# A change to a kernel

A Trainium2 kernel in raw Bass. Each change is traced through the code before it is run; then its result is given, and at the end why.

## The inputs

The reference program's inputs, by name, type and shape:

~~~text
r_ds_input: float32 [2048, 13]
r_sp_input: int32 [2048, 26]
L0_rec_emb_tables: float32 [26, 12500, 32]
L0_rec_lin_tables: float32 [26, 12500, 1]
L0_rec_lin_w: float32 [1, 13]
L0_rec_lin_b: float32 [1]
L0_rec_w1: float32 [256, 45]
L0_rec_b1: float32 [256]
L0_rec_w2: float32 [128, 256]
L0_rec_b2: float32 [128]
L0_rec_fw: float32 [1, 128]
L0_rec_fb: float32 [1]
~~~

## The kernel

This version passes the check below. Parts that the changes do not touch are left out, as marked.

~~~python
import itertools
import concourse.bass as bass
from concourse import mybir
from contextlib import ExitStack
def build_deep_fm(nc, cats, dense_rows, dense_cols, first, sparse, cols, table, tabs, w1x, w2t, b2c, fwc, linw, out):
    fp32 = mybir.dt.float32
    bf16 = mybir.dt.bfloat16
    fp16 = mybir.dt.float16
    f32r = mybir.dt.float32r
    i32 = mybir.dt.int32
    ALU = mybir.AluOpType
    ACT = mybir.ActivationFunctionType
    AX = mybir.AxisListType
    P = 128
    X, B = w1x.shape[0], dense_rows.shape[1]
    TILES = B // P
    F = sparse.shape[1] // TILES
    ROWS = table.shape[0] // F
    CATS = cats
    APART_BY = (ROWS - CATS) // 127
    W = table.shape[1]
    E = W - 1
    H1 = w1x.shape[1]
    H2 = w2t.shape[1]
    HC = H1 // P
    MMF = tabs.shape[0]
    J, CHUNKS = 14, 7
    CS = J * W
    TW = CHUNKS * CS
    assert tabs.shape[2] == TW
    TB = 4
    N = TB * P
    BLOCKS = TILES // TB
    SUMMED = MMF - 1
    A0, B0 = 2 * TB, TILES - 2
    PEF = [MMF if A0 <= t < A0 + TB or t >= B0 else SUMMED for t in range(TILES)]
    GF = [F - PEF[t] for t in range(TILES)]
    GMAX = max(GF)
    SQ, SUM, BOTH = slice(0, E), slice(E, 2 * E), slice(E, E + W)
    LIN = slice(2 * E, 2 * E + 1)
    X_PAIRS, X_LIN, X_DENSE = slice(0, E), slice(E, W), slice(W, X)
    X_SQ, X_END, X_LAST_LIN = slice(2 * E, 3 * E), slice(0, 3 * E), slice(3 * E, 3 * E + 1)
    X_GAP = slice(E, 2 * E)
    V = E + W
    D = linw.shape[1]
    RING = 4
    SLOTS = 3 * CHUNKS
    R = MMF * TILES
    FIRST_ACT = 2
    SINGLE = 5
    def casts_until(f, k):
        return CHUNKS * f + (k + 1 if f < MMF - 1 else min(k, SINGLE) + 1)
    MUL, SHIFT = 293, 12
    assert all(h * MUL >> SHIFT == h // J for h in range(J * CHUNKS))
    JOBS = [(f, b * TB) for f in range(SUMMED) for b in range(BLOCKS)] + [(SUMMED, A0), (SUMMED, B0)]
    NJ = len(JOBS)
    SIZE = [TB] * (NJ - 1) + [2]
    PAIR = [sum(SIZE[:j]) // 2 for j in range(NJ)]
    PAIRS = sum(SIZE) // 2
    CANDS = 3
    DVE_GATES = [3, 2, 2, 2, 2] + [3] * (NJ - 9) + [2] * 4
    ACT_GATES = [CHUNKS - n for n in DVE_GATES]
    DVE_UNTIL = [sum(DVE_GATES[:j]) for j in range(NJ + 1)]
    ACT_UNTIL = [sum(ACT_GATES[:j]) for j in range(NJ + 1)]
    FIRST_OF = [min(j for j, (g, t) in enumerate(JOBS) if g == f) for f in range(MMF)]
    SUMMED_OF = [JOBS.index((SUMMED - 1, b * TB)) for b in range(BLOCKS)]
    APART = [t for t in range(TILES) if PEF[t] > SUMMED]
    CHUNK_AT = {(FIRST_OF[f - 1] + c // 2, c % 2): [(f, c)] for f in range(1, MMF - 1) for c in range(CHUNKS)}
    CHUNK_AT[0, 1][:0] = CHUNK_AT.pop((0, 0))
    LAST_AT = {(FIRST_OF[MMF - 2] + c // 4, c % 4): c for c in range(SINGLE)}
    LAST_CAST = FIRST_OF[MMF - 2] + 2
    TILE_AT = {2 * t + 2: t for t in range(TILES - 5)}
    TILE_AT[NJ - 7] = TILES - 5
    TILE_IN = {NJ - 4: TILES - 4, NJ - 3: TILES - 3}
    LAST = TILES - 1
    SPLIT = GF[LAST] - 5
    END_PARTS = [range(SPLIT, GF[LAST] - 2), range(GF[LAST] - 2, GF[LAST] - 1), range(GF[LAST] - 1, GF[LAST])]
    def gathered_until(t):
        return 16 * sum(GF[u] for u in range(t % RING, t + 1, RING))
    def codes_until(j):
        return 16 * (j // 3 + (j % 3 == 2))
    TURN, L1A, L1B, L2, L3 = range(5)
    AT = {(0, 6): TURN, (1, 6): L1A, (2, 2): L1B, (3, 0): L2, (3, 5): L3}
    GROUPS = [range(0, TB), range(TB, 2 * TB), range(B0 - 2, B0), range(A0, A0 + TB), range(B0, B0 + 1), range(B0 + 1, TILES)]
    PAIR_G, A_G, E_G, F_G = range(2, 6)
    HIDDEN = {SUMMED_OF[0] + 2: 0, SUMMED_OF[1] + 2: 1}
    AT_A = {(2, 3): TURN, (2, 6): L1A, (3, 1): L1B, (3, 4): L2}
    HALVES = (0, 4)
    AHEAD = 400
    LET_OF = [[30, 30, 30, 440, 40, 40, 40, 340]] + [[135, 101] * TB] * (NJ - 5) + [[175] * 8, [175] * 8, [150] * 8, [280] * 4]
    LET = [0] + list(itertools.accumulate(itertools.chain.from_iterable(LET_OF)))
    assert len(LET) == 1 + sum(SIZE) * len(HALVES)
    assert AHEAD + LET[-1] > 100 * sum(GF)
    def begun_until(n):
        return min(h for h in range(len(LET)) if AHEAD + LET[h] > 100 * n)
    COLS = [slice(g[0] % TB * P, g[-1] % TB * P + P) for g in GROUPS]
    SAMPLES = [slice(g[0] * P, g[-1] * P + P) for g in GROUPS]
    codes_dram = nc.dram_tensor("codes_dram", (R, P), fp16).ap()
    ctx = ExitStack()
    with ctx:
        def sb(name, shape, dt=fp32):
            return ctx.enter_context(nc.sbuf_tensor(name, shape, dt))
        def pb(name, shape, dt=fp32):
            return ctx.enter_context(nc.psum_tensor(name, shape, dt))
        def sem(name):
            return ctx.enter_context(nc.semaphore(name))
        field_base = sb("field_base", [P, F], i32)
        last_row_i = sb("last_row_i", [P, 1], i32)
        last_row = sb("last_row", [P, 1])
        first_raw = sb("first_raw", [P, F + TILES], i32)
        first_wrap = sb("first_wrap", [P, F + TILES], i32)
        key_cat = sb("key_cat", [P, TILES], i32)
        key_hi = sb("key_hi", [P, TILES], i32)
        key_lo = sb("key_lo", [P, TILES], i32)
        key_code = sb("key_code", [P, TILES], fp16)
        idx_raw = sb("idx_raw", [P, TILES * F], i32)
        idx_wrap = sb("idx_wrap", [P, TILES * F], i32)
        row_idx = sb("row_idx", [P, TILES * F], i32)
        rows = [sb(f"rows{k}", [P, GMAX * W]) for k in range(RING)]
        squares = sb("squares", [P, GMAX * E])
        sums = sb("sums", [P, 2, V])
        end_rows = sb("end_rows", [P, GF[LAST] - SPLIT, V])
        col_raw = sb("col_raw", [R, P], i32)
        col_wrap = sb("col_wrap", [R, P], i32)
        col_hi = sb("col_hi", [R, P], i32)
        col_code = sb("col_code", [R, P], fp16)
        codes = [sb(f"codes{k}", [P, N], fp16) for k in range(3)]
        distance = sb("distance", [P, max(ACT_GATES), N], bf16)
        gates = sb("gates", [P, SLOTS, N], f32r)
        key_i = sb("key_i", [P, 2, CHUNKS], i32)
# ... lines 131 to 168 left out
        TOTAL = [bank_b, bank_b, bank_b, bank_a, bank_b, bank_b]
# ... lines 170 to 172 left out
        YP = [bank_b, bank_b, bank_b, end[1][:, 1, :], bank_a, bank_a]
# ... lines 174 to 181 left out
        codes_in = [sem(f"codes_in{k}") for k in range(3)]
        made_ids = sem("made_ids")
        made_idle = sem("made_idle")
        made_ident = sem("made_ident")
        consts_made = sem("consts_made")
        idx_step = sem("idx_step")
        idx_set = sem("idx_set")
        col_step = sem("col_step")
        sub_step = sem("sub_step")
        mask_made = sem("mask_made")
        gaps_cleared = sem("gaps_cleared")
        w1_scaled = sem("w1_scaled")
        high_made = sem("high_made")
        high_shown = sem("high_shown")
        low_made = sem("low_made")
        key_spread = sem("key_spread")
        key_copied = sem("key_copied")
        distance_made = sem("distance_made")
        dve_gates = sem("dve_gates")
        act_gates = sem("act_gates")
        half_tile_begun = sem("half_tile_begun")
        half_matched = sem("half_matched")
        first_matched = sem("first_matched")
        dense_summed = sem("dense_summed")
        lin_added = sem("lin_added")
        gates_used = sem("gates_used")
        picked = sem("picked")
        pick_summed = sem("pick_summed")
        picks_squared = sem("picks_squared")
        picks_reduced = sem("picks_reduced")
        last_squared = sem("last_squared")
        gathered = [sem(f"gathered{k}") for k in range(RING)]
        gathered_end = [sem(f"gathered_end{k}") for k in range(3)]
        end_squared = sem("end_squared")
        squared = sem("squared")
        reduced = sem("reduced")
        folded = sem("folded")
        sums_squared = sem("sums_squared")
        lin_copied = sem("lin_copied")
        x_made = sem("x_made")
        h1_done = sem("h1_done")
        h1_made = [sem(f"h1_made{c}") for c in range(HC)]
        h2_done = sem("h2_done")
        h2_made = sem("h2_made")
        y_done = sem("y_done")
        y_summed = sem("y_summed")
        y_made = sem("y_made")
        stored = [sem(f"stored{k}") for k in range(2)]
        block = ctx.enter_context(nc.Block(no_gpsimd_drain=True))
        @block.sync
        def _(sp):
            sp.dma_start(first_raw[:, :], first).then_inc(first_idx_in, 16)
            for c in range(CHUNKS):
                sp.dma_start(stage[:, c * CS:(c + 1) * CS], tabs[0, :, c * CS:(c + 1) * CS]).then_inc(first_in[c], 16)
                if c == 1:
                    sp.dma_start(col_raw[:, :], cols).then_inc(cols_in, 16)
            sp.dma_start(idx_raw[:, :], sparse).then_inc(idx_in, 16)
            sp.wait_ge(gaps_cleared, 2)
            sp.dma_start(xT[X_DENSE, :], dense_rows).then_inc(weights_in, 16)
            sp.dma_start(w1_sb[0:X, :], w1x).then_inc(weights_in, 16)
            sp.dma_start(w2_sb[:, :, :], w2t.rearrange("(c p) n -> p c n", p=P)).then_inc(weights_in, 16)
            sp.dma_start(b2_sb[:, :], b2c).then_inc(weights_in, 16)
            sp.dma_start(fw_sb[:, :], fwc).then_inc(weights_in, 16)
# ... lines 245 to 249 left out
            def load_codes(j):
                f, t = JOBS[j]
                src = codes_dram[f * TILES + t:f * TILES + t + SIZE[j], :].rearrange("t p -> (t p)")
                sp.dma_start(codes[j % 3][:, 0:SIZE[j] * P],
                             src.unsqueeze(0).broadcast_to([P, SIZE[j] * P])).then_inc(codes_in[j % 3], 16)
# ... lines 255 to 260 left out
                    sp.wait_ge(distance_made, ACT_UNTIL[j - 2])
                    if j > 4:
                        sp.wait_ge(key_copied, j - 4)
                    load_codes(j)
            for m in range(len(GROUPS)):
                sp.wait_ge(y_made, m + 1)
                sp.dma_start(out[SAMPLES[m], :].rearrange("n o -> o n"),
                             y_last if m == F_G else y[:, m % 2, COLS[m]]).then_inc(stored[m % 2], 16)
            sp.wait_ge(stored[0], 16 * 3)
            sp.wait_ge(stored[1], 16 * 3)
        @block.gpsimd
        def _(pool):
            pool.iota(field_base[:, :], pattern=[[ROWS, F]], base=0, channel_multiplier=0).then_inc(made_ids, 1)
            pool.iota(last_row_i[:, :], pattern=[[1, 1]], base=CATS - 1, channel_multiplier=APART_BY).then_inc(made_ids, 1)
            pool.iota(key_i[:, 0, :], pattern=[[P, CHUNKS]], base=0, channel_multiplier=1).then_inc(made_ids, 1)
            pool.iota(key_i[:, 1, :], pattern=[[-P, CHUNKS]], base=0, channel_multiplier=-1).then_inc(made_ids, 1)
            pool.iota(sub_i[:, :], pattern=[[1, J]], base=0, channel_multiplier=0).then_inc(made_ids, 1)
            pool.memset(ident[:, :], 0.0).then_inc(made_ident, 1)
            pool.wait_ge(made_ident, 1)
            pool.affine_select(out=ident[:, :], in_=ident[:, :], compare_op=ALU.not_equal, fill=1.0,
                               base=0, pattern=[[-1, P]], channel_multiplier=1).then_inc(made_ident, 1)
            for t in range(TILES):
                if t < 2:
                    pool.wait_ge(idx_set, t + 1)
                if t >= RING:
                    pool.wait_ge(reduced, 2 * (t - RING + 1))
                pool.nop(nofuse=True)
                for g in range(GF[t]):
                    n = sum(GF[:t]) + g
                    if begun_until(n) > 0:
                        pool.wait_ge(half_tile_begun, begun_until(n))
                        pool.nop(nofuse=True)
                    at = t * F + F - GF[t] + g
                    to, landed = rows[t % RING][:, g * W:(g + 1) * W], gathered[t % RING]
                    if t == LAST and g >= SPLIT:
                        to, landed = end_rows[:, g - SPLIT, BOTH], gathered_end[max(0, g - END_PARTS[0][-1])]
                    pool.indirect_dma_start(
                        out=to, out_offset=None, in_=table[:, :],
                        in_offset=bass.IndirectOffsetOnAxis(ap=row_idx[:, at:at + 1], axis=0),
                    ).then_inc(landed, 16)
        @block.vector
        def _(dve):
            def first_rows():
                nc.vector.tensor_scalar(first_wrap[:, :], first_raw[:, :], 0, CATS, ALU.is_lt, ALU.mult).then_inc(key_step, 1)
                dve.wait_ge(key_step, 2)
                nc.vector.scalar_tensor_tensor(first_wrap[:, :], first_raw[:, :], last_row[:, 0:1], first_wrap[:, :], ALU.min,
                                               ALU.add).then_inc(key_step, 1)
                dve.wait_ge(key_step, 3)
                nc.vector.scalar_tensor_tensor(row_idx[:, 0:F], first_wrap[:, 0:F], 0, field_base[:, :], ALU.max,
                                               ALU.add).then_inc(idx_set, 1)
                nc.vector.tensor_scalar(key_cat[:, :], first_wrap[:, F:], 0, CATS - 1, ALU.max, ALU.min).then_inc(key_step, 1)
                dve.wait_ge(key_step, 4)
                nc.vector.tensor_scalar(key_hi[:, :], key_cat[:, :], 7, None, ALU.arith_shift_right).then_inc(key_step, 1)
                nc.vector.tensor_scalar(key_lo[:, :], key_cat[:, :], P - 1, None, ALU.bitwise_and).then_inc(key_step, 1)
                dve.wait_ge(key_step, 6)
                nc.vector.tensor_scalar(key_hi[:, :], key_hi[:, :], MUL, None, ALU.mult).then_inc(key_step, 1)
                dve.wait_ge(key_step, 7)
                nc.vector.tensor_scalar(key_cat[:, :], key_hi[:, :], SHIFT, None, ALU.arith_shift_right).then_inc(key_step, 1)
                dve.wait_ge(key_step, 8)
                nc.vector.scalar_tensor_tensor(key_code[:, :], key_cat[:, :], P, key_lo[:, :], ALU.mult,
                                               ALU.add).then_inc(key_step, 1)
            def other_rows():
                nc.vector.tensor_scalar(idx_wrap[:, :], idx_raw[:, :], 0, CATS, ALU.is_lt, ALU.mult).then_inc(idx_step, 1)
                dve.wait_ge(idx_step, 1)
                nc.vector.scalar_tensor_tensor(idx_wrap[:, :], idx_raw[:, :], last_row[:, 0:1], idx_wrap[:, :], ALU.min,
                                               ALU.add).then_inc(idx_step, 1)
                dve.wait_ge(idx_step, 2)
                nc.vector.scalar_tensor_tensor(
                    row_idx[:, F:].rearrange("p (t f) -> p t f", f=F), idx_wrap[:, F:].rearrange("p (t f) -> p t f", f=F),
                    0, field_base[:, :].unsqueeze(1).broadcast_to([P, TILES - 1, F]), ALU.max, ALU.add).then_inc(idx_set, 1)
            def find_codes(part):
                if part == 0:
# ... lines 333 to 337 left out
                    dve.wait_ge(col_step, 2)
                    nc.vector.tensor_scalar(col_raw[:, :], col_wrap[:, :], 0, None, ALU.max).then_inc(col_step, 1)
                    dve.wait_ge(col_step, 3)
                    nc.vector.tensor_scalar(col_hi[:, :], col_raw[:, :], 7, None, ALU.arith_shift_right).then_inc(col_step, 1)
                else:
                    nc.vector.tensor_scalar(col_wrap[:, :], col_raw[:, :], P - 1, None, ALU.bitwise_and).then_inc(col_step, 1)
                    dve.wait_ge(col_step, 5)
# ... lines 345 to 350 left out
            def find_subs():
                nc.vector.tensor_scalar(sub_hi[:, :].rearrange("p (t f) -> p t f", f=MMF),
                                        idx_wrap[:, :].rearrange("p (t f) -> p t f", f=F)[:, :, 0:MMF], 0, CATS - 1,
                                        ALU.max, ALU.min).then_inc(sub_step, 1)
                dve.wait_ge(sub_step, 1)
                nc.vector.tensor_scalar(sub_hi[:, :], sub_hi[:, :], 7, None, ALU.arith_shift_right).then_inc(sub_step, 1)
# ... lines 357 to 364 left out
            def make_mask(b):
                t = slice(b * TB, (b + 1) * TB)
                c = slice(b * TB * MMF, (b + 1) * TB * MMF)
                nc.vector.tensor_tensor(mask[:, t, :, :].rearrange("p t f s -> p (t f) s"),
                                        sub_of[:, c].unsqueeze(2).broadcast_to([P, TB * MMF, J]),
                                        sub_id[:, :].unsqueeze(1).broadcast_to([P, TB * MMF, J]),
                                        ALU.is_equal).then_inc(mask_made, 1)
            def make_gates(j, k0, k1):
                if j < 2:
                    dve.wait_ge(key_spread, 2 * j + 1)
                else:
                    dve.wait_ge(key_copied, j - 1)
                for k in range(k0, k1):
                    g = j * CHUNKS + k
                    if g >= SLOTS:
                        dve.wait_ge(gates_used, g - SLOTS + 1)
                    nc.vector.tensor_scalar(gates[:, g % SLOTS, 0:SIZE[j] * P], bank_a[:, 0:SIZE[j] * P], key_of[:, k:k + 1], None,
                                            ALU.is_equal).then_inc(dve_gates, 1)
            def low_piece(f, c0, c1):
                dve.wait_ge(high_made, casts_until(f, c1 - 1))
                nc.vector.tensor_tensor(low[f % 2][:, c0:c1, :].rearrange("p c m -> p (c m)"),
                                        stage[:, c0 * CS:c1 * CS],
                                        high[f % 2][:, c0:c1, :].rearrange("p c m -> p (c m)"),
                                        ALU.subtract).then_inc(low_made, 1)
            def low_chunk(f, c):
                dve.wait_ge(high_shown, (f - 1) * CHUNKS + c + 1)
                nc.vector.tensor_tensor(low[f % 2][:, c, :], stage[:, c * CS:(c + 1) * CS], bank_b[:, 0:CS],
                                        ALU.subtract).then_inc(low_made, 1)
            def pick(j, h):
                f, t = JOBS[j][0], JOBS[j][1] + 2 * h
                p = PAIR[j] + h
                if h == 0:
                    dve.wait_ge(half_matched, j + 1)
                else:
                    dve.wait_ge(gates_used, (j + 1) * CHUNKS)
                if p >= 2:
                    dve.wait_ge(pick_summed, p - 1)
                dve.wait_ge(mask_made, t // TB + 1)
                nc.vector.tensor_tensor(masked[p % 2][:, :, :].rearrange("p t (s w) -> p t s w", w=W),
                                        cand[p % CANDS][:, :, 0:CS].rearrange("p t (s w) -> p t s w", w=W),
                                        mask[:, t:t + 2, f, :].unsqueeze(3).broadcast_to([P, 2, J, W]),
                                        ALU.mult).then_inc(picked, 1)
                dve.wait_ge(picked, p + 1)
                to = picks[:, t:t + 2, f, :]
                if f == SUMMED:
                    to = last_picks[:, APART.index(t):APART.index(t) + 2, BOTH]
                nc.vector.tensor_reduce(to, masked[p % 2][:, :, :].rearrange("p t (s w) -> p t w s", w=W),
                                        AX.X, ALU.add).then_inc(pick_summed, 1)
            def pick_last(i):
                p, t = PAIRS - 1, B0 + i
                if i == 0:
                    dve.wait_ge(first_matched, 1)
                else:
                    dve.wait_ge(gates_used, NJ * CHUNKS)
                dve.wait_ge(pick_summed, p - 1)
                nc.vector.tensor_tensor(masked[p % 2][:, i, :].rearrange("p (s w) -> p s w", w=W),
                                        cand[p % CANDS][:, i, 0:CS].rearrange("p (s w) -> p s w", w=W),
                                        mask[:, t, SUMMED, :].unsqueeze(2).broadcast_to([P, J, W]),
                                        ALU.mult).then_inc(picked, 1)
                dve.wait_ge(picked, p + 1 + i)
                nc.vector.tensor_reduce(last_picks[:, TB + i, BOTH], masked[p % 2][:, i, :].rearrange("p (s w) -> p w s", w=W),
                                        AX.X, ALU.add).then_inc(pick_summed, 1)
            def sum_dense():
                dve.wait_ge(weights_in, 16 * 7)
                nc.vector.tensor_tensor(dense_sb[:, :, :], dense_sb[:, :, :],
                                        linw_sb[:, :].unsqueeze(1).broadcast_to([P, TILES, D]),
                                        ALU.mult).then_inc(dense_summed, 1)
                dve.wait_ge(dense_summed, 1)
                nc.vector.tensor_reduce(dense_lin[:, :], dense_sb[:, :, :], AX.X, ALU.add).then_inc(dense_summed, 1)
            def sum_picks(b, i0, i1, parts):
                c = slice(b * TB + i0, b * TB + i1)
                dve.wait_ge(pick_summed, 2 * (SUMMED_OF[b] + 1))
                dve.wait_ge(reduced, 2 * min(b * TB + TB, B0))
                nc.vector.tensor_reduce(pick_sums[:, c, BOTH], picks[:, c, 0:parts, :].rearrange("p t f w -> p t w f"),
                                        AX.X, ALU.add).then_inc(picks_reduced, 1)
            def add_dense(b, n):
                c = slice(b * TB, (b + 1) * TB)
                dve.wait_ge(dense_summed, 2)
                dve.wait_ge(picks_reduced, n)
                nc.vector.tensor_tensor(pick_sums[:, c, V - 1], pick_sums[:, c, V - 1], dense_lin[:, c],
                                        ALU.add).then_inc(lin_added, 1)
            def sum_pick_squares(b, i0, i1, parts, n):
                c = slice(b * TB + i0, b * TB + i1)
                dve.wait_ge(picks_squared, n)
                nc.vector.tensor_reduce(pick_sums[:, c, SQ], pick_sq[:, c, 0:parts, :].rearrange("p t f e -> p t e f"),
                                        AX.X, ALU.add).then_inc(picks_reduced, 1)
            def sum_rows(t, n, f0, f1, to, to_sq):
                nc.vector.tensor_reduce(to, rows[t % RING][:, f0 * W:f1 * W]
                                        .rearrange("p (f w) -> p w f", w=W), AX.X, ALU.add).then_inc(reduced, 1)
                dve.wait_ge(squared, n + 1)
                nc.vector.tensor_reduce(to_sq, squares[:, f0 * E:f1 * E]
                                        .rearrange("p (f e) -> p e f", e=E), AX.X, ALU.add).then_inc(reduced, 1)
            def sum_tile(t):
                dve.wait_ge(gathered[t % RING], gathered_until(t))
                sum_rows(t, t, 0, GF[t], picks[:, t, SUMMED, :], pick_sq[:, t, SUMMED, :])
            def make_x(m):
                w = COLS[m]
                dve.wait_ge(sums_squared, m + 1)
                nc.vector.tensor_tensor(xT[X_PAIRS, SAMPLES[m]], sum_sq[SUM, w], TOTAL[m][SQ, w], ALU.subtract).then_inc(x_made, 1)
            def copy_sums(m):
                dve.wait_ge(folded, m + 1)
                nc.vector.tensor_copy(x_and_y[X_SQ, SAMPLES[m]], TOTAL[m][SQ, COLS[m]]).then_inc(x_made, 1)
                nc.vector.tensor_copy(x_and_y[X_LAST_LIN, SAMPLES[m]], TOTAL[m][LIN, COLS[m]]).then_inc(lin_copied, 1)
            def relu1(m, c):
                w = COLS[m]
                dve.wait_ge(h1_done, m * HC + c + 1)
                nc.vector.tensor_scalar(h1[:, c, w], (H1A, H1B)[c][m][:, w], 0.0, None, ALU.max).then_inc(h1_made[c], 1)
            def add_lin(m):
                w = COLS[m]
                dve.wait_ge(y_done, m + 1)
                dve.wait_ge(lin_copied, m + 1)
                if m >= 2:
                    dve.wait_ge(stored[m % 2], 16 * (m // 2))
                nc.vector.tensor_tensor(y[:, m % 2, w], YP[m][0:1, w], xT[X_LIN, SAMPLES[m]],
                                        ALU.add).then_inc(y_summed, 1)
            nc.vector.memset(idle[:, :], 0.0).then_inc(made_idle, 1)
            nc.vector.memset(x_and_y[X_GAP, SAMPLES[F_G]], 0.0).then_inc(gaps_cleared, 1)
            nc.vector.memset(w1_sb[X_GAP, :], 0.0).then_inc(gaps_cleared, 1)
            dve.wait_ge(made_ids, 5)
            nc.vector.tensor_copy(last_row[:, :], last_row_i[:, :]).then_inc(key_step, 1)
            nc.vector.tensor_copy(key_of[:, :], key_i[:, 0, :]).then_inc(consts_made, 1)
            nc.vector.tensor_copy(minus_key[:, :], key_i[:, 1, :]).then_inc(consts_made, 1)
            nc.vector.memset(one[:, :], 1.0).then_inc(consts_made, 1)
            dve.wait_ge(made_ident, 2)
            nc.vector.tensor_copy(ident16[:, :], ident[:, :]).then_inc(consts_made, 1)
# ... lines 490 to 532 left out
                pick(j, 1)
                for f, c in CHUNK_AT.get((j, 1), ()):
                    low_chunk(f, c)
                if (j, 2) in LAST_AT:
                    low_chunk(MMF - 1, LAST_AT[j, 2])
                if j < BLOCKS - 1:
                    make_mask(j + 1)
                if j + 1 in HIDDEN:
                    make_x(HIDDEN[j + 1])
                if j in SUMMED_OF[:-1]:
                    b = SUMMED_OF.index(j)
                    sum_picks(b, 0, TB, MMF)
                    add_dense(b, 2 * b + 1)
                if (j, 3) in LAST_AT:
                    low_chunk(MMF - 1, LAST_AT[j, 3])
                if j == LAST_CAST:
                    low_piece(MMF - 1, SINGLE, CHUNKS)
                if j in TILE_AT:
                    sum_tile(TILE_AT[j])
                if j == 5:
                    dve.wait_ge(weights_in, 16 * 7)
                    nc.vector.tensor_scalar(w1_sb[X_SQ, :], w1_sb[X_PAIRS, :], -0.5, None, ALU.mult).then_inc(w1_scaled, 1)
                    nc.vector.tensor_scalar(w1_sb[X_PAIRS, :], w1_sb[X_PAIRS, :], 0.5, None, ALU.mult).then_inc(w1_scaled, 1)
                    sum_dense()
            sum_picks(BLOCKS - 1, 0, 2, MMF)
            sum_picks(BLOCKS - 1, 2, TB, SUMMED)
            add_dense(BLOCKS - 1, 2 * BLOCKS)
            sum_pick_squares(BLOCKS - 1, 0, 2, MMF, BLOCKS)
            sum_pick_squares(BLOCKS - 1, 2, TB, SUMMED, BLOCKS + 1)
            make_x(PAIR_G)
            pick(NJ - 2, 0)
            dve.wait_ge(gathered[B0 % RING], gathered_until(B0))
            sum_rows(B0, B0, 0, GF[B0], sums[:, 0, BOTH], sums[:, 0, SQ])
            pick(NJ - 2, 1)
            add_lin(PAIR_G)
            make_x(A_G)
            pick_last(0)
            make_x(E_G)
            dve.wait_ge(gathered[LAST % RING], gathered_until(LAST) - 16 * (GF[LAST] - SPLIT))
            sum_rows(LAST, LAST, 0, SPLIT, sums[:, 1, BOTH], sums[:, 1, SQ])
            pick_last(1)
            add_lin(A_G)
            copy_sums(F_G)
            add_lin(E_G)
            relu1(F_G, 1)
        @block.scalar
        def _(act):
            def high_piece(f, c0, c1):
                nc.scalar.copy(high[f % 2][:, c0:c1, :].rearrange("p c m -> p (c m)"),
                               stage[:, c0 * CS:c1 * CS]).then_inc(high_made, 1)
            def high_chunk(f, c):
                if c == 0:
                    act.wait_ge(stage_in, 16 * f)
                    if f >= 2:
                        act.wait_ge(gates_used, FIRST_OF[f - 1] * CHUNKS)
                high_piece(f, c, c + 1)
                act.wait_ge(high_made, casts_until(f, c))
                act.wait_ge(low_made, casts_until(f, c) - 1)
                nc.scalar.copy(bank_b[:, 0:CS], high[f % 2][:, c, :]).then_inc(high_shown, 1)
            def copy_keys(j):
                act.wait_ge(codes_in[j % 3], codes_until(j))
                act.wait_ge(dve_gates, DVE_UNTIL[j])
                nc.scalar.copy(bank_a[:, 0:SIZE[j] * P], codes[j % 3][:, 0:SIZE[j] * P]).then_inc(key_copied, 1)
            def measure(j, k):
                c = DVE_GATES[j] + k
                keys = bank_b if j < 2 else codes[j % 3]
                nc.scalar.activation(distance[:, k, 0:SIZE[j] * P], keys[:, 0:SIZE[j] * P], ACT.Square,
                                     bias=minus_key[:, c:c + 1]).then_inc(distance_made, 1)
            def clip(j, k):
                g = j * CHUNKS + DVE_GATES[j] + k
                act.wait_ge(distance_made, ACT_UNTIL[j] + k + 1)
                if g >= SLOTS:
                    act.wait_ge(gates_used, g - SLOTS + 1)
                nc.scalar.activation(gates[:, g % SLOTS, 0:SIZE[j] * P], distance[:, k, 0:SIZE[j] * P], ACT.Relu, bias=one[:, 0:1],
                                     scale=-1.0).then_inc(act_gates, 1)
            def make_gates(j, k0, k1):
                act.wait_ge(act_gates, ACT_UNTIL[j - 1] + min(k1, ACT_GATES[j - 1]))
                for k in range(k0, k1):
                    measure(j, k)
                for k in range(k0, k1):
                    clip(j, k)
            def square_picks(b, i0, i1):
                c = slice(b * TB + i0, b * TB + i1)
                act.wait_ge(pick_summed, 2 * (SUMMED_OF[b] + 1))
                nc.scalar.activation(pick_sq[:, c, 0:SUMMED, :], picks[:, c, 0:SUMMED, 0:E],
                                     ACT.Square).then_inc(picks_squared, 1)
            def square_last(i0, i1):
                act.wait_ge(pick_summed, PAIRS - 3 + i1 // 2 if i1 <= TB else PAIRS - 1 + i1 - TB)
                nc.scalar.activation(last_picks[:, i0:i1, SQ], last_picks[:, i0:i1, SUM],
                                     ACT.Square).then_inc(last_squared, 1)
            def square_rows(t, at, f0, f1):
                if at >= 1:
                    act.wait_ge(reduced, 2 * at)
                nc.scalar.activation(
                    squares[:, f0 * E:f1 * E].rearrange("p (f e) -> p f e", e=E),
                    rows[t % RING][:, f0 * W:f1 * W].rearrange("p (f w) -> p f w", w=W)[:, :, 0:E],
                    ACT.Square).then_inc(squared, 1)
            def square_tile(t):
                act.wait_ge(gathered[t % RING], gathered_until(t))
                square_rows(t, t, 0, GF[t])
            def square_sums(m):
                w = COLS[m]
                act.wait_ge(folded, m + 1)
                if m >= 1:
                    act.wait_ge(x_made, m)
                nc.scalar.activation(sum_sq[SUM, w], TOTAL[m][SUM, w], ACT.Square).then_inc(sums_squared, 1)
                if m < F_G:
                    nc.scalar.copy(xT[X_LIN, SAMPLES[m]], TOTAL[m][LIN, w]).then_inc(lin_copied, 1)
            def relu1(m, c):
                w = COLS[m]
                act.wait_ge(h1_done, m * HC + c + 1)
                nc.scalar.activation(h1[:, c, w], (H1A, H1B)[c][m][:, w], ACT.Relu).then_inc(h1_made[c], 1)
            def relu2(m):
                w = COLS[m]
                act.wait_ge(h2_done, m + 1)
                nc.scalar.activation(h2[:, w], H2P[m][:, w], ACT.Relu, bias=b2_sb[:, 0:1]).then_inc(h2_made, 1)
            def sigmoid(m):
                w = COLS[m]
                act.wait_ge(y_summed, m + 1)
                nc.scalar.activation(y[:, m % 2, w], y[:, m % 2, w], ACT.Sigmoid).then_inc(y_made, 1)
            def square_end(part):
                f = slice(END_PARTS[part][0] - SPLIT, END_PARTS[part][-1] + 1 - SPLIT)
                act.wait_ge(gathered_end[part], 16 * len(END_PARTS[part]))
                nc.scalar.activation(end_rows[:, f, SQ], end_rows[:, f, SUM], ACT.Square).then_inc(end_squared, 1)
            def square_last_sums(m):
                act.wait_ge(folded, m + 1)
                nc.scalar.activation(x_and_y[X_PAIRS, SAMPLES[m]], TOTAL[m][SUM, COLS[m]], ACT.Square).then_inc(sums_squared, 1)
            def last_sigmoid(m):
                w = COLS[m]
                act.wait_ge(y_done, m + 1)
                nc.scalar.activation(y_last, YP[m][0:1, w], ACT.Sigmoid).then_inc(y_made, 1)
            def high_first(c):
                act.wait_ge(first_in[c], 16)
                high_piece(0, c, c + 1)
            high_first(0)
            act.wait_ge(consts_made, 4)
            act.wait_ge(key_spread, 2)
            measure(0, 0)
            high_first(1)
            high_first(2)
            for k in range(ACT_GATES[0]):
# ... lines 674 to 676 left out
                clip(0, k)
            act.wait_ge(key_spread, 4)
            make_gates(1, 0, ACT_GATES[1])
            act.wait_ge(weights_in, 16 * 7)
            for j in range(NJ - 2):
                if j in HIDDEN:
# ... lines 683 to 693 left out
                if j in HIDDEN:
                    relu1(HIDDEN[j], 1)
                else:
                    make_gates(j + 2, FIRST_ACT, ACT_GATES[j + 2])
                for at in range(1, 4):
                    if (j, at) in LAST_AT:
                        high_chunk(MMF - 1, LAST_AT[j, at])
                if j == LAST_CAST:
                    high_piece(MMF - 1, SINGLE, CHUNKS)
                for f, c in CHUNK_AT.get((j, 1), ()):
                    high_chunk(f, c)
                if j in TILE_AT:
                    square_tile(TILE_AT[j])
                if j in TILE_IN:
                    square_tile(TILE_IN[j])
                if j in HIDDEN:
                    make_gates(j + 2, FIRST_ACT, ACT_GATES[j + 2])
                    relu2(HIDDEN[j])
                    sigmoid(HIDDEN[j])
            square_picks(BLOCKS - 1, 0, 2)
            square_picks(BLOCKS - 1, 2, TB)
            square_sums(PAIR_G)
            square_tile(B0)
            relu1(PAIR_G, 0)
            relu1(PAIR_G, 1)
            square_last(0, 2)
            relu2(PAIR_G)
            square_last(2, TB)
            square_sums(A_G)
            sigmoid(PAIR_G)
            relu1(A_G, 0)
            square_last(TB, TB + 1)
            relu1(A_G, 1)
            square_sums(E_G)
            act.wait_ge(gathered[LAST % RING], gathered_until(LAST) - 16 * (GF[LAST] - SPLIT))
            square_rows(LAST, LAST, 0, SPLIT)
            relu2(A_G)
            relu1(E_G, 0)
            relu1(E_G, 1)
            square_end(0)
            square_end(1)
            square_last(TB + 1, TB + 2)
            square_end(2)
            relu2(E_G)
            square_last_sums(F_G)
            relu1(F_G, 0)
            sigmoid(A_G)
            sigmoid(E_G)
            relu2(F_G)
            last_sigmoid(F_G)
        @block.tensor
        def _(pe):
            def chunk(j, i, k):
                f = JOBS[j][0]
                g = j * CHUNKS + k
                if i == 0:
                    if k < DVE_GATES[j]:
                        pe.wait_ge(dve_gates, DVE_UNTIL[j] + k + 1)
                    else:
                        pe.wait_ge(act_gates, ACT_UNTIL[j] + (k - DVE_GATES[j]) + 1)
                    if j == FIRST_OF[f] and (f < MMF - 1 or k <= SINGLE):
                        pe.wait_ge(low_made, casts_until(f, k))
                to = cand[(PAIR[j] + i // 2) % CANDS][:, i % 2, 0:CS]
                gate = gates[:, g % SLOTS, i * P:(i + 1) * P]
                first = nc.tensor.matmul(to, gate, high[f % 2][:, k, :], start=(k == 0), stop=False)
                if k in HALVES:
                    first.then_inc(half_tile_begun, 1)
                last = nc.tensor.matmul(to, gate, low[f % 2][:, k, :], start=False, stop=(k == CHUNKS - 1))
                if i == SIZE[j] - 1:
                    last.then_inc(gates_used, 1)
                elif i == 1 and k == CHUNKS - 1:
                    last.then_inc(half_matched, 1)
                elif j == NJ - 1 and k == CHUNKS - 1:
                    last.then_inc(first_matched, 1)
            def turn(m, t, parts=()):
                last = turn_picks(m, t, not parts and t not in APART)
                if t in APART:
                    last = turn_last_picks(m, t, not parts)
                for at in parts:
                    last = turn_rows(m, t, at, at == parts[-1])
                return last
            def turn_picks(m, t, end_of=False):
                c = slice(t % TB * P, (t % TB + 1) * P)
                return nc.tensor.matmul(TOTAL[m][0:V, c], pick_sums[:, t, :], ident[:, :], start=True, stop=end_of)
            def turn_last_picks(m, t, end_of):
                c = slice(t % TB * P, (t % TB + 1) * P)
                i = APART.index(t)
                pe.wait_ge(last_squared, i // 2 + 1 if i < TB else i - TB + 3)
                return nc.tensor.matmul(TOTAL[m][0:V, c], last_picks[:, i, :], ident[:, :], start=False, stop=end_of)
            def turn_rows(m, t, at, end_of):
                c = slice(t % TB * P, (t % TB + 1) * P)
                pe.wait_ge(reduced, 2 * (B0 + at) + 2)
                return nc.tensor.matmul(TOTAL[m][0:V, c], sums[:, at, :], ident[:, :], start=False, stop=end_of)
            def layer1(m, k):
                w = COLS[m]
                pe.wait_ge(x_made, m + 1)
                if m == F_G:
                    pe.wait_ge(sums_squared, m + 1)
                elif k == 0:
                    pe.wait_ge(lin_copied, m + 1)
                elif H1A[m] is H1B[m]:
                    pe.wait_ge(h1_made[0], m + 1)
                x = X_END if m == F_G else slice(0, X)
                nc.tensor.matmul((H1A, H1B)[k][m][:, w], w1_sb[x, k * P:(k + 1) * P], x_and_y[x, SAMPLES[m]], start=True,
                                 stop=True).then_inc(h1_done, 1)
            def layer2(m):
                w = COLS[m]
                if H1A[m] is H1B[m]:
                    pe.wait_ge(h1_made[1], m + 1)
                for k in range(HC):
                    pe.wait_ge(h1_made[k], m + 1)
                    last = nc.tensor.matmul(H2P[m][:, w], w2_sb[:, k, :], h1[:, k, w], start=(k == 0), stop=(k == HC - 1))
                last.then_inc(h2_done, 1)
            def layer3(m):
                w = COLS[m]
                pe.wait_ge(h2_made, m + 1)
                nc.tensor.matmul(YP[m][0:1, w], fw_sb[:, :], h2[:, w], start=(m < F_G), stop=True).then_inc(y_done, 1)
            def linear(m):
                pe.wait_ge(y_summed, m)
                pe.wait_ge(lin_copied, m + 1)
                nc.tensor.matmul(YP[m][0:1, COLS[m]], one[X_LAST_LIN, :], x_and_y[X_LAST_LIN, SAMPLES[m]], start=True, stop=False,
                                 tile_position=(3 * E, 0))
            def turn_group(m, reductions, dense):
                pe.wait_ge(y_summed, m)
                pe.wait_ge(picks_reduced, reductions)
                pe.wait_ge(lin_added, dense)
                for t in GROUPS[m]:
                    last = turn(m, t)
                last.then_inc(folded, 1)
            spare = cand[(PAIRS - 1) % CANDS][:, 0, :]
            def idle_products(count):
                for n in range(count):
                    nc.tensor.matmul(spare, idle[:, 0:P], idle[:, :], start=True, stop=True)
            pe.wait_ge(made_idle, 1)
            idle_products(7)
            def spread_keys(j, bank):
                for t in range(TB):
                    last = nc.tensor.matmul(bank[:, t * P:(t + 1) * P],
                                            key_code[:, j * TB + t:j * TB + t + 1].broadcast_to([P, P]), ident16[:, :],
                                            start=True, stop=True)
                last.then_inc(key_spread, 1)
            pe.wait_ge(consts_made, 4)
# ... lines 836 to 847 left out
            for j in range(1, NJ - 1):
                for i in range(TB):
                    p = PAIR[j] + i // 2
                    if i % 2 == 0 and p >= CANDS:
                        pe.wait_ge(picked, p - CANDS + 1)
                    for k in range(CHUNKS):
                        chunk(j, i, k)
                        if j in HIDDEN and (i, k) in AT:
                            m, step = HIDDEN[j], AT[i, k]
                            if step == TURN:
# ... lines 858 to 862 left out
                            elif step == L3:
                                layer3(m)
                            else:
                                layer1(m, step - L1A)
                        elif j == NJ - 2 and (i, k) in AT_A:
                            step = AT_A[i, k]
                            if step == TURN:
                                turn_group(PAIR_G, 2 * BLOCKS + 1, BLOCKS)
                            elif step == L2:
                                layer2(PAIR_G)
                            else:
                                layer1(PAIR_G, step - L1A)
            j = NJ - 1
# ... lines 876 to 895 left out
            pe.wait_ge(picks_reduced, 2 * BLOCKS + 2)
            turn(E_G, B0, (0,)).then_inc(folded, 1)
            chunk(j, 1, 2)
            layer2(A_G)
# ... lines 900 to 903 left out
            layer1(E_G, 1)
            turn_picks(F_G, LAST)
            turn_rows(F_G, LAST, 1, False)
            layer2(E_G)
            turn_last_picks(F_G, LAST, False)
            pe.wait_ge(picked, PAIRS)
            idle_products(1)
            for part in range(len(END_PARTS)):
                pe.wait_ge(end_squared, part + 1)
                for g in END_PARTS[part]:
                    last = nc.tensor.matmul(TOTAL[F_G][0:V, COLS[F_G]], end_rows[:, g - SPLIT, :], ident[:, :],
                                            start=False, stop=(g == GF[LAST] - 1))
            last.then_inc(folded, 1)
            layer3(E_G)
# ... lines 918 to 922 left out
def kernel(r_ds_input, r_sp_input, L0_rec_emb_tables, L0_rec_lin_tables, L0_rec_lin_w, L0_rec_lin_b,
# ... lines 924 to 930 left out
    B = sp.shape[0]
    F, C, E = emb.shape
    H1, H2 = w1.shape[0], w2.shape[0]
    P, M = 128, 8
    J, CHUNKS = 14, 7
    zero = np.zeros((1, H1), w1.dtype)
    both = np.concatenate([emb, lin], axis=2)
    def by_lo(a):
        m, c, w = a.shape
        a = np.concatenate([a, np.zeros((m, CHUNKS * J * P - c, w), a.dtype)], axis=1)
        return np.ascontiguousarray(a.reshape(m, CHUNKS, J, P, w).transpose(0, 3, 1, 2, 4)).reshape(m, P, CHUNKS * J * w)
    arrays = {
        "dense_rows": np.concatenate([np.ascontiguousarray(ds.T), np.ones((1, B), ds.dtype)], axis=0),
# ... lines 944 to 958 left out
    aps = [nc.dram_tensor(n, a.shape, mybir.dt.from_np(a.dtype), kind="ExternalInput").ap()
           for n, a in arrays.items()]
    out = nc.dram_tensor("out", (ds.shape[0], 1), mybir.dt.float32, kind="ExternalOutput").ap()
    build_deep_fm(nc, C, *aps, out)
    return run_bass_kernel_spmd(nc, [arrays], core_ids=[0]).results[0]["out"]
~~~

## The check

Each version is built for the chip and then run in the instruction-level simulator with its race detector on. The run must end, and the outputs must be finite and agree with the reference within bounds. A version can fail by a data race, a semaphore race, a deadlock, NaN or inf, wrong values, a read of memory that it has not written, or a refusal by the build. The simulator fills memory that was never written with NaN and refuses most reads of bytes that still belong to an earlier tile. The race detector takes semaphore waits and drains, with what follows from them, as order. Queue order serves between TensorE's matmuls and transposes, except in the row-tile case below; on another engine it does not order a compute instruction's write after an earlier compute instruction's read, whatever the distance. It also counts as data races, when nothing orders them, two engines on one PSUM bank and 32-partition quadrant, reads included; two matmuls from different row tiles of one tiling mode into one bank and quadrant; and two Pool instructions in which different Q7 cores both read or both write the same 16 partitions, the cores being counted from each operand's start partition. A wait on an engine's compute instruction covers its earlier compute instructions. Most reads of SBUF or PSUM bytes last written under another tensor's name are refused, padding included.

## Change 1, to the kernel above

~~~diff
--- before.py
+++ after.py
@@ -93,6 +93,9 @@
     assert AHEAD + LET[-1] > 100 * sum(GF)
     def begun_until(n):
         return min(h for h in range(len(LET)) if AHEAD + LET[h] > 100 * n)
+    def landed_at(n):
+        t = max(u for u in range(TILES) if sum(GF[:u]) <= n)
+        return t % RING, 16 * (n + 1 - sum(GF[u] for u in range(t) if u % RING != t % RING))
     COLS = [slice(g[0] % TB * P, g[-1] % TB * P + P) for g in GROUPS]
     SAMPLES = [slice(g[0] * P, g[-1] * P + P) for g in GROUPS]
     codes_dram = nc.dram_tensor("codes_dram", (R, P), fp16).ap()
@@ -290,6 +293,10 @@
                     if begun_until(n) > 0:
                         pool.wait_ge(half_tile_begun, begun_until(n))
                         pool.nop(nofuse=True)
+                    if n >= 2 and not (t == LAST and g >= SPLIT + 2):
+                        slot, count = landed_at(n - 2)
+                        pool.wait_ge(gathered[slot], count)
+                        pool.nop(nofuse=True)
                     at = t * F + F - GF[t] + g
                     to, landed = rows[t % RING][:, g * W:(g + 1) * W], gathered[t % RING]
                     if t == LAST and g >= SPLIT:
~~~

### Trace

1. The hunks in order.
   - Hunk 1 adds `landed_at(n)`, plain Python over `GF`, `TILES` and `RING`. It returns a slot number and a semaphore count, and touches no buffer.
   - Hunk 2, in the Pool gather loop, adds `pool.wait_ge(gathered[slot], count)` and `pool.nop(nofuse=True)` before each `indirect_dma_start` with `n >= 2`, except for `t == LAST and g >= SPLIT + 2`. It touches semaphores `gathered[0..3]`. No tile, bank, shape or operand changes.

2. Is the arithmetic of `landed_at` right? `t` is the tile that holds gather n. The subtraction removes earlier tiles of other slots, so the count is 16 × (same-slot gathers up to and including n).
   - For n = 0: t = 0, result (0, 16).
   - For n = GF[0]: t = 1, the subtracted sum is GF[0], result (1, 16).
   - For the first gather of tile 4: GF[1]+GF[2]+GF[3] is subtracted, result (0, 16·(GF[0]+1)).
   
   This agrees with `gathered_until(t)` at a tile's last gather, so the count is exact.

3. Can the wait ask for a count that never comes? In tile LAST, gathers with `g >= SPLIT` signal `gathered_end`, not `gathered`. The last gather that waits there has g = SPLIT + 1, whose n − 2 is g = SPLIT − 1, and that one does signal `gathered[LAST % RING]`. Every awaited gather was issued earlier on the Pool queue and depends on nothing later. `not (t == LAST and g >= SPLIT + 2)` closes the deadlock question.

4. Which increments can meet the first new wait? By hand for t = 0:
   - `pool.wait_ge(idx_set, 1)`, then g = 0: n = 0, no new wait, gather 0 is issued with `.then_inc(landed, 16)` on `gathered[0]`.
   - g = 1: n = 1, no new wait, gather 1 is issued, also +16 on `gathered[0]`.
   - g = 2: n = 2, `landed_at(0)` gives `pool.wait_ge(gathered[0], 16)`.
   
   At that wait both gather 0 and gather 1 may be in flight. Does tile 0 have a third gather? `SPLIT = GF[LAST] - 5` with a nonempty `range(0, SPLIT)` use gives GF[LAST] ≥ 6, and tile 0 has `PEF` = SUMMED, one less than LAST's MMF, so GF[0] ≥ 7. The trip exists.

5. Does something order gather 0's completion before gather 1's? `begun_until(0)`, `begun_until(1)` and `begun_until(2)` are 0, because `AHEAD` = 400 exceeds 0, 100 and 200, so no wait stands between the two issues. Both leave from Pool, but the Trainium skill's DMA page states that DMAs of one queue are spread over engines that finish independently, and that with two in flight on one semaphore a wait for the earlier one's count can pass on increments of the later one. The value 16 may therefore be gather 1's sixteen, or a mix of the two. The wait meant for gather 0 has more than one possible source.

6. A middle trip: g = 5 of tile 0 waits for 64, meant for gather 3, while gather 4 is already issued on the same `gathered[0]`. Gather 4's +16 can again stand in for an unlanded part of gather 3. At g = 1 of tile 1, n − 2 is tile 0's last gather and the count is tile 0's full total; gather n − 1 signals `gathered[1]`, so that trip is unambiguous. At g = 0 of tile 1 the awaited gather is tile 0's last but one, with the last also in flight on `gathered[0]`, so the ambiguity is back. In tile LAST, g = SPLIT waits for SPLIT − 2 while SPLIT − 1 is outstanding; g = SPLIT + 1 waits for the full count.

7. Do the unchanged waits share the problem? `sum_tile` and `square_tile` wait `gathered_until(t)`, the total of everything issued into that slot; tile t + RING enters only after `pool.wait_ge(reduced, 2 * (t - RING + 1))`. The end parts have three separate semaphores. All these are full totals, so they stay exact and no reader sees unlanded rows.

8. Is data endangered? The new waits guard no buffer; they only throttle issue. `rows` offsets, `row_idx` and the consumers' waits are unchanged, so values and memory order stay as before. The added `nop` follows the existing form beside `half_tile_begun`.

9. Weighing: no deadlock, no data race and no changed value follows. The fault is that nearly every new wait takes an intermediate value of a semaphore with two unordered DMA increments outstanding, beginning with `pool.wait_ge(gathered[0], 16)` at n = 2. It does not depend on a lucky schedule, since nothing ever orders gathers 0 and 1. The forecast is a semaphore race on `gathered[0]`, reported at that wait.

Verdict before the run: it fails with a semaphore race (chance of passing: 8 in 100).

### Result

The version failed with a semaphore race.

~~~text
SemaphoreRace: Pool (I-201) waits for semaphore $147 gathered0 >= 16, which can be met by Pool (I-196) (incremented it to 16) and also by Pool (I-199) (incremented it to 32): on hardware the wait may pass after either.
~~~

## Trying a fix

Step 5 found this fault: I-196 and I-199 are gathers 0 and 1, whose increments to 16 and 32 both can meet `gathered0 >= 16`. Step 6 lists its repeats. Waiting on issued totals before each even gather keeps the cap of two without new semaphores or consumer waits.

~~~diff
--- before.py
+++ after.py
@@ -294,8 +294,9 @@
                         pool.wait_ge(half_tile_begun, begun_until(n))
                         pool.nop(nofuse=True)
-                    if n >= 2 and not (t == LAST and g >= SPLIT + 2):
-                        slot, count = landed_at(n - 2)
-                        pool.wait_ge(gathered[slot], count)
-                        pool.nop(nofuse=True)
+                    if n >= 2 and n % 2 == 0 and not (t == LAST and g >= SPLIT + 2):
+                        signalled = range(n - 2, min(n, sum(GF[:LAST]) + SPLIT))
+                        for slot, count in dict(map(landed_at, signalled)).items():
+                            pool.wait_ge(gathered[slot], count)
+                            pool.nop(nofuse=True)
                     at = t * F + F - GF[t] + g
                     to, landed = rows[t % RING][:, g * W:(g + 1) * W], gathered[t % RING]
~~~

Each new wait now asks for everything issued on its semaphore, so every later increment follows the wait. Across a tile border the dictionary holds two slots, both at full totals. The main risk is a count that never comes: at `g == SPLIT + 1` gather n - 1 signals `gathered_end[0]`, and the `min` drops it. Consumers keep their waits and buffers. Another fault hidden by the first remains possible but unlikely. Chance of passing: 91 in 100.

The patched version passed the check.

The run confirms that waits on issued totals clear the race without a deadlock; the patched version was not run on a chip. The patch cures the fault but orders more than needed: an even gather now waits for gather n - 1 as well as n - 2, except at `g == SPLIT + 1`, so the rolling overlap is given up. The cap of two holds only up to `g == SPLIT + 1` of tile LAST: as in the failing version, the three gathers after it get no new wait, so not each even gather waits. The message does not name the gathers, but only the wait at n = 2 asks `gathered[0]` for 16, and only gathers 0 and 1 stand before it on the Pool queue, so I-196 and I-199 are these two.

## Why change 1 failed

The deciding rule is in the Trainium skill's DMA page: a wait for an earlier DMA's count can be met by a later DMA's increments on a shared semaphore. Before the change no printed wait took a count below the total issued on its `gathered` semaphore, which protected these lines.

On a chip, an early pass would only loosen the throttle: these waits guard no buffer, and consumers wait on full totals. By the code, only the checker objects; not run on a chip.

The trace in hindsight. Steps 4 and 5 decided it. Step 7 quotes the `reduced` wait with the loop's own `t`: for tile t + RING the count is 2 * (t + 1). Recounted: n = 5 waits for 64; the first gather of tile 4 has count 16·(GF[0]+1); in the failing version the last waiting gather, g = SPLIT + 1, awaits g = SPLIT - 1; GF[0] is GF[LAST] + 1. The exactness of `landed_at` in step 2 did not help, because an exact count was still an intermediate value. Only step 7's claim about every reader reaches into left-out lines, since the vector engine's sums for the tiles of `TILE_IN` are not printed. The patched version leaves `landed_at` as it was and changes only at which gathers, and for which earlier gathers, its count is awaited.

To carry over. When a throttle adds a wait on a DMA semaphore that several DMAs share, list the DMAs in flight on it at that wait. An increment that the count leaves out can meet the wait unless it is ordered after the wait, or after the increments that the wait counts. Where the issuing queue itself waits for the total issued so far, every later increment is ordered after the wait.
